# A change to a kernel

A Trainium2 kernel in Tile for eight cores. Each change is traced through the code before it is run; then its result is given, and at the end why.

## The inputs

From the reference program:

~~~python
kernel_name = 'mk_sandwich_d1_jaxref_r8_ac9704'
~~~

The reference program's inputs, by name, type and shape, before any split over the cores:

~~~text
L0_attn_x: bfloat16 [16, 512, 128]
L0_attn_Wq: bfloat16 [128, 512]
L0_attn_Wk: bfloat16 [128, 512]
L0_attn_Wv: bfloat16 [128, 512]
L0_attn_Wo: bfloat16 [512, 128]
L0_ffn_w1_w: bfloat16 [512, 128]
L0_ffn_w1_s: bfloat16 [512]
L0_ffn_w2_w: bfloat16 [512, 128]
L0_ffn_w2_s: bfloat16 [512]
L0_ffn_h1_w: bfloat16 [512, 512]
L0_ffn_h1_s: bfloat16 [512]
L0_ffn_h2_w: bfloat16 [512, 512]
L0_ffn_h2_s: bfloat16 [512]
L0_ffn_w3_w: bfloat16 [128, 512]
L0_ffn_w3_s: bfloat16 [128]
~~~

## The kernel

This version passes the check below.

~~~python
import numpy as np
import ml_dtypes
import concourse.bass as bass
import concourse.tile as tile
from concourse import mybir
BF = mybir.dt.bfloat16
F = mybir.dt.float32
AF = mybir.ActivationFunctionType
OP = mybir.AluOpType
GAMMA = 0.99
EPS = 1e-5
ACT_P = (
    (("As", 0), ("Ms", 0), ("A2", 0), ("Ms", 1)),
)
NB = 2
T = 512
def input_shard_spec():
    return {"L0_attn_x": (("core_a", "core_b", "hbm"), None, None)}
def _tables():
    p = np.arange(128)
    j = np.arange(4)
    eps2 = EPS * GAMMA ** (-2.0 * (2 * p[:, None] + 256 * (j // 2)[None, :] + (j % 2)[None, :]))
    ginv = GAMMA ** (-1.0 * (p[:, None] + 128 * j[None, :]))
    gt = np.broadcast_to(GAMMA ** np.arange(T)[None, :], (128, T))
    return np.ascontiguousarray(np.concatenate([eps2, ginv, gt], axis=1).astype(np.float32))
def kernel(tc, ins, outs):
    nc = tc.nc
    out = outs[0]
    x = ins["L0_attn_x"]
    tab_d = nc.inline_tensor(_tables(), name="ktab")
    from contextlib import ExitStack
    with ExitStack() as es:
        cp = es.enter_context(tc.sbuf_pool(name="const", bufs=1))
        wp = es.enter_context(tc.sbuf_pool(name="work", bufs=2))
        pp = es.enter_context(tc.psum_pool(name="pp", bufs=2))
        def sc_pair():
            return pp.tile([128, 1024], F, name="sc")
        def gn_bank(dt=F):
            return pp.tile([128, 512 if dt == F else 1024], dt, name="gn" if dt == F else "gnb", tag="gn", bufs=4)
        xn = cp.tile([128, NB, 2, 2, 128], BF, name="xn")
        tab = cp.tile([128, 8 + T], F, name="tab")
        wqkv = cp.tile([128, 3, 512], BF, name="wqkv")
        Wo = cp.tile([128, 4, 128], BF, name="Wo")
        xv = x.rearrange("b (h p j) d -> p b h j d", h=2, j=2)
        nc.sync.dma_start(out=xn[:, 0], in_=xv[:, 0])
        nc.scalar.dma_start(out=wqkv[:, 0], in_=ins["L0_attn_Wq"][:, :])
        nc.sync.dma_start(out=wqkv[:, 1], in_=ins["L0_attn_Wk"][:, :])
        nc.sync.dma_start(out=wqkv[:, 2], in_=ins["L0_attn_Wv"][:, :])
        nc.sync.dma_start(out=tab[:], in_=tab_d[:])
        nc.sync.dma_start(out=xn[:, 1], in_=xv[:, 1])
        raw = {}
        for n, ko, ki in (("w1", 4, 1), ("w2", 4, 1), ("h1", 4, 4), ("h2", 4, 4), ("w3", 1, 4)):
            w = cp.tile([128, ko, ki * 128], BF, name="raw_" + n)
            nc.sync.dma_start(out=w[:], in_=ins[f"L0_ffn_{n}_w"].rearrange("(k p) i -> p k i", p=128))
            sv = cp.tile([128, ko], BF, name="s_" + n)
            nc.sync.dma_start(out=sv[:], in_=ins[f"L0_ffn_{n}_s"].rearrange("(k p) -> p k", p=128))
            raw[n] = (w, sv, ko, ki)
        nc.sync.dma_start(out=Wo[:], in_=ins["L0_attn_Wo"].rearrange("(g p) d -> p g d", p=128))
        eps2 = tab[:, 0:4]
        ginv = tab[:, 4:8]
        gt = tab[:, 8:8 + T]
        eps1 = cp.tile([128, 4], F, name="eps1")
        nc.vector.memset(eps1[:], EPS)
        mhalf = cp.tile([128, 4], F, name="mhalf")
        nc.vector.memset(mhalf[:], -0.5)
        warm = cp.tile([128, 4], F, name="warm")
        nc.gpsimd.tensor_tensor(warm[:], eps1[:], mhalf[:], op=OP.pow)
        zero = cp.tile([128, 512], BF, name="zero")
        nc.vector.memset(zero[:], 0.0)
        ident = cp.tile([128, 128], BF, name="ident")
        m_le = cp.tile([128, 128], BF, name="m_le")
        m_lt = cp.tile([128, 128], BF, name="m_lt")
        m_bd = cp.tile([128, 128], BF, name="m_bd")
        for m in (ident, m_le, m_lt, m_bd):
            nc.vector.memset(m[:], 1.0)
        tri = dict(pattern=[[1, 128]], fill=0.0, base=0, channel_multiplier=-1)
        bd3 = m_bd[:].rearrange("p (b r) -> p b r", r=32)
        def build_ident():
            nc.gpsimd.affine_select(ident[:], ident[:], compare_op=OP.is_equal, **tri)
            nc.gpsimd.affine_select(m_le[:], m_le[:], compare_op=OP.is_ge, **tri)
        def build_masks():
            nc.gpsimd.affine_select(m_lt[:], m_lt[:], compare_op=OP.is_gt, **tri)
            nc.gpsimd.affine_select(bd3, bd3, pattern=[[-32, 4], [0, 32]], compare_op=OP.is_ge, fill=0.0, base=0, channel_multiplier=1)
            nc.gpsimd.affine_select(bd3, bd3, pattern=[[32, 4], [0, 32]], compare_op=OP.is_ge, fill=0.0, base=31, channel_multiplier=-1)
        wT = {}
        def prep_scale(n, k0, k1):
            w, sv, ko, ki = raw[n]
            for k in range(k0, k1):
                if n == "w2":
                    nc.vector.tensor_scalar(w[:, k], w[:, k], sv[:, k:k + 1], 0.5, op0=OP.mult, op1=OP.mult)
                else:
                    nc.vector.tensor_scalar(w[:, k], w[:, k], sv[:, k:k + 1], None, op0=OP.mult)
        def prep_tr(n, i0, per, eng):
            w, sv, ko, ki = raw[n]
            if n not in wT:
                wT[n] = cp.tile([128, ki, ko * 128], BF, name="T_" + n)
            ps = gn_bank(BF)
            for i in range(i0, i0 + per):
                for k in range(ko):
                    c = ((i - i0) * ko + k) * 128
                    nc.tensor.transpose(ps[:, c:c + 128], w[:, k, i * 128:(i + 1) * 128], ident[:])
            dst = wT[n][:, i0:i0 + per].rearrange("p a b -> p (a b)")
            if eng:
                nc.vector.tensor_copy(dst, ps[:, 0:512])
            else:
                nc.scalar.copy(dst, ps[:, 0:512])
        def all_prep():
            prep_scale("w1", 0, 4)
            prep_scale("w2", 0, 4)
            yield
            prep_tr("w1", 0, 1, 1)
            prep_scale("w3", 0, 1)
            yield
            prep_tr("w2", 0, 1, 0)
            prep_scale("h1", 0, 2)
            yield
            prep_tr("w3", 0, 4, 1)
            prep_scale("h1", 2, 4)
            yield
            for i in range(4):
                prep_tr("h1", i, 1, i % 2)
                prep_scale("h2", i, i + 1)
                yield
            for i in range(4):
                prep_tr("h2", i, 1, i % 2)
                yield
        def rstd_of(mv, eps_ap, name):
            r = wp.tile([128, 2], F, name=name)
            nc.gpsimd.tensor_tensor(r[:], mv[:, :, 1], eps_ap, op=OP.add)
            nc.gpsimd.tensor_tensor(r[:], r[:], mhalf[:, 0:2], op=OP.pow)
            return r
        def stats(src2, name):
            st = wp.tile([128, 2, 6], F, name=name + "_st")
            mv = wp.tile([128, 2, 2], F, name=name + "_mv")
            for j in range(2):
                nc.vector.bn_stats(st[:, j], src2[:, j])
            for j in range(2):
                nc.vector.bn_aggr(mv[:, j], st[:, j])
            return mv
        def normed(dst, src2, mv, r):
            for j in range(2):
                nc.vector.tensor_scalar(dst[:, j], src2[:, j], mv[:, j, 0:1], r[:, j:j + 1], op0=OP.subtract, op1=OP.mult)
        def norm_steps(src2, name, dst_view, gap):
            mv = stats(src2, name)
            r = rstd_of(mv, eps1[:, 0:2], name + "_r")
            for _ in range(gap):
                yield
            xh = wp.tile([128, 2, 128], BF, name=name + "_xh")
            normed(xh, src2, mv, r)
            if gap > 1:
                yield
            ps = gn_bank(BF)
            for j in range(2):
                nc.tensor.transpose(ps[:, j * 128:(j + 1) * 128], xh[:, j], ident[:])
            if gap:
                yield
            nc.vector.tensor_copy(dst_view, ps[:, 0:256].rearrange("d (j p) -> d j p", j=2))
        class Unit:
            def __init__(self, idx, b, h, gp, xT, oT, prev):
                self.b, self.h, self.gp, self.oT, self.prev = b, h, gp, oT, prev
                self.xT = xT[:, 256 * h:256 * h + 256]
                self.acts = ACT_P[idx % len(ACT_P)]
                self.gc = [slice((2 * gp + gl) * 128, (2 * gp + gl + 1) * 128) for gl in range(2)]
            def pT(self):
                out = []
                for w in range(2):
                    ps = gn_bank()
                    for gl in range(2):
                        nc.tensor.matmul(ps[:, gl * 256:(gl + 1) * 256], wqkv[:, w, self.gc[gl]], self.xT, start=True, stop=True, skip_group_check=True)
                    t = wp.tile([128, 512], BF, name="qk"[w] + "T", bufs=4)
                    nc.scalar.copy(t[:], ps[:])
                    out.append(t)
                self.qT, self.kT = out
            def pN(self):
                gb = ginv[:, 2 * self.h:2 * self.h + 2].unsqueeze(2).broadcast_to([128, 2, 256])
                cols = slice(self.gp * 256, self.gp * 256 + 256)
                out = []
                for w in (1, 2, 0):
                    ps = gn_bank()
                    for i in range(2):
                        nc.tensor.matmul(ps[:, i * 256:(i + 1) * 256], self.xT[:, i * 128:(i + 1) * 128], wqkv[:, w, cols], start=True, stop=True, skip_group_check=True)
                    t = wp.tile([128, 2, 256], BF, name="qkv"[w] + "n", bufs=5)
                    pv = ps[:].rearrange("p (i d) -> p i d", i=2)
                    if w == 2:
                        nc.vector.tensor_tensor(t[:], pv, gb, op=OP.mult)
                    else:
                        nc.scalar.copy(t[:], pv)
                    if w == 1:
                        self.kw = wp.tile([128, 2, 256], BF, name="kw", bufs=5)
                        nc.gpsimd.tensor_tensor(self.kw[:], t[:], gb, op=OP.mult)
                    out.append(t)
                self.kn, self.vn, self.qn = out
            def state_mm(self, ps, src, names, i, first):
                for z, (lh, rh) in enumerate(names):
                    L, R = getattr(src, lh), getattr(src, rh)
                    for gl in range(2):
                        c = slice(gl * 128, (gl + 1) * 128)
                        o = (2 * z + gl) * 128
                        nc.tensor.matmul(ps[:, o:o + 128], L[:, i, c], R[:, i, c],
                                         start=(first and z == 0 and gl == 0), stop=True, skip_group_check=True)
            def state_evac(self, dst, ps, nz):
                nc.vector.tensor_tensor(dst, ps[:, 0:nz * 256].rearrange("p (z d) -> p z d", d=128),
                                        m_bd[:].unsqueeze(1).broadcast_to([128, 2 * nz, 128]), op=OP.mult)
            def state_a(self, names, tag):
                nz = len(names)
                ps = gn_bank()
                t = wp.tile([128, 2, 2 * nz, 128], BF, name=tag)
                if self.h == 1:
                    for i in range(2):
                        self.state_mm(ps, self.prev, names, i, i == 0)
                    self.state_evac(t[:, 0], ps, nz)
                return ps, t, names
            def state_b(self, part):
                ps, t, names = part
                self.state_mm(ps, self, names, 0, self.h == 0)
                self.state_evac(t[:, 1], ps, len(names))
                return t
            def scores(self, lT, rT, strict, nm, bufs):
                t = wp.tile([128, 4, 4, 128], BF, name=nm, bufs=bufs)
                for hp in range(2):
                    ps = sc_pair()
                    for s in range(4):
                        for h in (2 * hp, 2 * hp + 1):
                            c = (h % 2) * 512 + s * 128
                            nc.tensor.matmul(ps[:, c:c + 128],
                                             lT[32 * h:32 * h + 32, s * 128:(s + 1) * 128],
                                             rT[32 * h:32 * h + 32, s * 128:(s + 1) * 128],
                                             start=True, stop=True, skip_group_check=True)
                    bv = ps[:].rearrange("p (s t) -> p s t", t=128)
                    tv = t[:, 2 * hp:2 * hp + 2].rearrange("p h s t -> p (h s) t")
                    if (nm, hp) in self.acts:
                        nc.scalar.copy(tv, bv)
                        nc.gpsimd.affine_select(tv, tv, pattern=[[0, 8], [1, 128]],
                                                compare_op=OP.is_gt if strict else OP.is_ge,
                                                fill=0.0, base=0, channel_multiplier=-1)
                    else:
                        nc.vector.tensor_tensor(tv, bv, (m_lt if strict else m_le)[:].unsqueeze(1).broadcast_to([128, 8, 128]), op=OP.mult)
                return t
            def intra(self, bank, lh, mat):
                for s in range(4):
                    gl, il = s // 2, s % 2
                    for h in range(4):
                        c0 = gl * 128 + h * 32
                        nc.tensor.matmul(bank[32 * h:32 * h + 32, s * 128:(s + 1) * 128], lh[:, il, c0:c0 + 32], mat[:, h, s],
                                         start=False, stop=True, skip_group_check=True)
            def inter_slots(self):
                return [(gl, il, slice((2 * gl + il) * 128, (2 * gl + il + 1) * 128)) for il in ((1,) if self.h == 0 else (0, 1)) for gl in range(2)]
            def inter(self, bank, S, R, first):
                for n, (gl, il, c) in enumerate(self.inter_slots()):
                    nc.tensor.matmul(bank[:, c], S[:, il, gl], R[:, c], start=(first and n == 0), stop=True, skip_group_check=True)
            def sA(self):
                self.As = self.scores(self.kT, self.qT, False, "As", 3)
            def sM(self):
                self.Ms = self.scores(self.qT, self.kT, True, "Ms", 2)
            def sA2(self):
                self.A2 = self.scores(self.qT, self.wT, False, "A2", 2)
            def cs_a(self):
                self.pCS = self.state_a((("kn", "kw"), ("qn", "vn")), "CS")
            def cs_b(self):
                t = self.state_b(self.pCS)
                self.Ss, self.Cs = t[:, :, 0:2], t[:, :, 2:4]
            def g_a(self):
                self.pG = self.state_a((("kn", "Yn"),), "Gs")
            def g_b(self):
                self.Gs = self.state_b(self.pG)
            def w_inter(self):
                self.wb = gn_bank()
                self.inter(self.wb, self.Ss, self.qT, True)
            def w_intra(self):
                self.intra(self.wb, self.kw, self.As)
                self.wT = wp.tile([128, 512], BF, name="wT")
                nc.vector.tensor_tensor(self.wT[:].rearrange("p (g t) -> p g t", g=2), self.wb[:].rearrange("p (g t) -> p g t", g=2),
                                        gt[:, self.h * 256:self.h * 256 + 256].unsqueeze(1).broadcast_to([128, 2, 256]), op=OP.mult)
            def sY(self):
                yb = gn_bank()
                for n, (gl, il, c) in enumerate(self.inter_slots()):
                    nc.tensor.matmul(yb[:, (il * 2 + gl) * 128:(il * 2 + gl + 1) * 128], self.kT[:, c], self.Cs[:, il, gl],
                                     start=(n == 0), stop=True, skip_group_check=True)
                for s in range(4):
                    gl, il = s // 2, s % 2
                    for h in range(4):
                        c0 = gl * 128 + h * 32
                        nc.tensor.matmul(yb[:, il * 256 + c0:il * 256 + c0 + 32], self.Ms[:, h, s], self.vn[:, il, c0:c0 + 32],
                                         start=False, stop=True, skip_group_check=True)
                self.Yn = wp.tile([128, 2, 256], BF, name="Yn", bufs=5)
                nc.scalar.mul(self.Yn[:].rearrange("p i d -> p (i d)"), yb[:], -1.0)
            def o_inter(self):
                self.ob = gn_bank()
                self.inter(self.ob, self.Cs, self.wT, True)
                self.inter(self.ob, self.Gs, self.qT, False)
            def o_intra(self):
                self.intra(self.ob, self.Yn, self.As)
                self.intra(self.ob, self.vn, self.A2)
                nc.scalar.copy(self.oT[:, 2 * self.gp:2 * self.gp + 2].rearrange("p g t -> p (g t)"), self.ob[:])
        def post_steps(b, h, oT, send, gap):
            if gap > 1:
                yield
            ps = gn_bank()
            for j in range(2):
                for g in range(4):
                    nc.tensor.matmul(ps[:, j * 128:(j + 1) * 128],
                                     oT[:, g].rearrange("p (t j) -> p j t", j=2)[:, j], Wo[:, g],
                                     start=(g == 0), stop=(g == 3))
            y2 = wp.tile([128, 2, 128], F, name="y2")
            nc.scalar.copy(y2[:].rearrange("p j d -> p (j d)"), ps[:, 0:256])
            yield
            mv = stats(y2, "ln2")
            r = rstd_of(mv, eps2[:, 2 * h:2 * h + 2], "ln2_r")
            for _ in range(gap):
                yield
            yl = wp.tile([128, 2, 128], BF, name="yl")
            normed(yl, y2, mv, r)
            x2 = wp.tile([128, 2, 128], F, name="x2", bufs=3)
            nc.vector.tensor_tensor(x2[:], yl[:], xn[:, b, h], op=OP.add)
            x2T = wp.tile([128, 256], BF, name="x2T")
            yield
            yield from norm_steps(x2, "ln3", x2T[:].rearrange("d (j p) -> d j p", j=2), gap)
            yield
            h0 = wp.tile([128, 4, 256], BF, name="h0")
            flat = lambda ap: ap.rearrange("p a t -> p (a t)")
            for k2 in range(2):
                p1, p2 = gn_bank(), gn_bank()
                for nm, p in (("w1", p1), ("w2", p2)):
                    for kk in range(2):
                        k = 2 * k2 + kk
                        nc.tensor.matmul(p[:, kk * 256:(kk + 1) * 256], wT[nm][:, 0, k * 128:(k + 1) * 128], x2T[:], start=True, stop=True, skip_group_check=True)
                g = wp.tile([128, 512], BF, name="gate")
                nc.scalar.activation(g[:], p1[:], AF.Tanh, scale=0.5)
                sg = wp.tile([128, 512], BF, name="silu")
                nc.vector.scalar_tensor_tensor(sg[:], g[:], 1.0, p1[:], op0=OP.add, op1=OP.mult)
                nc.vector.tensor_tensor(flat(h0[:, 2 * k2:2 * k2 + 2]), p2[:], sg[:], op=OP.mult)
                yield
            cur = h0
            for n in ("h1", "h2"):
                nx = wp.tile([128, 4, 256], BF, name="act_" + n)
                for k2 in range(2):
                    p = gn_bank()
                    for kk in range(2):
                        k = 2 * k2 + kk
                        for i in range(4):
                            nc.tensor.matmul(p[:, kk * 256:(kk + 1) * 256], wT[n][:, i, k * 128:(k + 1) * 128], cur[:, i], start=(i == 0), stop=(i == 3), skip_group_check=True)
                    nc.scalar.activation(flat(nx[:, 2 * k2:2 * k2 + 2]), p[:], AF.Gelu)
                    yield
                cur = nx
            if gap > 1:
                yield
            ps = gn_bank()
            for j in range(2):
                for i in range(4):
                    nc.tensor.matmul(ps[:, j * 128:(j + 1) * 128], cur[:, i, j * 128:(j + 1) * 128], wT["w3"][:, i],
                                     start=(i == 0), stop=(i == 3))
            y2 = wp.tile([128, 2, 128], F, name="y2")
            nc.scalar.copy(y2[:].rearrange("p j d -> p (j d)"), ps[:, 0:256])
            yield
            mv = stats(y2, "ln4")
            r = rstd_of(mv, eps1[:, 0:2], "ln4_r")
            for _ in range(gap):
                yield
            yl = wp.tile([128, 2, 128], BF, name="yl4")
            normed(yl, y2, mv, r)
            final = cp.tile([128, 2, 128], BF, name=f"final{b}{h}")
            nc.vector.tensor_tensor(final[:], yl[:], x2[:], op=OP.add)
            for _ in range(gap):
                yield
            send(2 * b + h, final)
        every = [cp.tile([128, 8, 256], BF, name=f"every{k}") for k in range(4)]
        ov = out.rearrange("(r b) (h p j) d -> p b h r (j d)", b=NB, h=2, j=2)
        def send(k, final):
            cc.remote_dma_broadcast_einops(every[k][:], final[:].rearrange("p j d -> p (j d)"), remote_sem=cc.sems[k], repeat="R p f -> S p R f")
        def store(k):
            cc.wait_inc(cc.sems[k], 16, acquire=[every[k][:]])
            for r in range(0, 8, 4):
                nc.sync.dma_start(out=ov[:, k // 2, k % 2, r:r + 4], in_=every[k][:, r:r + 4])
        xTs = [wp.tile([128, T], BF, name="xT") for _ in range(NB)]
        oTs = [wp.tile([128, 4, 256], BF, name="oT", bufs=4) for _ in range(4)]
        U = []
        for idx in range(8):
            b, h, gp = idx // 4, (idx // 2) % 2, idx % 2
            U.append(Unit(idx, b, h, gp, xTs[b], oTs[2 * b + h], U[idx - 2] if h else None))
        def ln1(b, h, gap):
            return norm_steps(xn[:, b, h], "ln1", xTs[b][:, 256 * h:256 * h + 256].rearrange("d (p j) -> d j p", j=2), gap)
        lanes = []
        def warm_pe(n):
            wm = gn_bank()
            for _ in range(n):
                nc.tensor.matmul(wm[:], zero[:, 0:128], zero[:], start=True, stop=True)
        def point(k=1):
            for _ in range(k):
                for ln in list(lanes):
                    if next(ln, "end") == "end":
                        lanes.remove(ln)
        def ln1_rest():
            for b, h in ((0, 1), (1, 0), (1, 1)):
                yield from ln1(b, h, 2)
                yield
        ET = mybir.EngineType
        with tc.collective(replica_groups=[list(range(8))], shared_outs=[e[:] for e in every], sems=4) as cc:
            with tc.manual_schedule(engines={ET.PE, ET.Activation, ET.DVE, ET.Pool}):
                build_ident()
                warm_pe(10)
                for _ in ln1(0, 0, 0):
                    pass
                build_masks()
                lanes.append(ln1_rest())
                U[0].pT()
                U[0].pN()
                point()
                U[1].pT()
                U[0].sA()
                point()
                U[1].pN()
                point()
                U[0].sM()
                point()
                U[0].cs_a()
                U[0].cs_b()
                for n in range(8):
                    if n == 0:
                        lanes.append(all_prep())
                    has1, has2 = n + 1 < 8, n + 2 < 8
                    if has1:
                        U[n + 1].sA()
                    U[n].w_inter()
                    if n > 0:
                        U[n - 1].o_inter()
                    U[n].w_intra()
                    point()
                    if n > 0:
                        U[n - 1].o_intra()
                    if n in (2, 4, 6):
                        lanes.append(post_steps((n - 2) // 4, (n // 2 - 1) % 2, oTs[n // 2 - 1], send, 2))
                    if has1:
                        U[n + 1].cs_a()
                    if has2:
                        U[n + 2].pT()
                    point()
                    if has1:
                        U[n + 1].sM()
                    U[n].sY()
                    if has1:
                        U[n + 1].cs_b()
                    point()
                    U[n].g_a()
                    point()
                    U[n].sA2()
                    point()
                    U[n].g_b()
                    if has2:
                        U[n + 2].pN()
                    point()
                U[7].o_inter()
                U[7].o_intra()
                warm_pe(6)
                lanes.append(post_steps(1, 1, oTs[3], send, 1))
                while lanes:
                    point()
                for k in range(4):
                    store(k)
~~~

## The check

Each version is built for the chip and then run in the instruction-level simulator with its race detector on. The run must end, and the outputs must be finite and agree with the reference within bounds. A version can fail by a data race, a semaphore race, a deadlock, NaN or inf, wrong values, a read of memory that it has not written, or a refusal by the build. The simulator fills memory that was never written with NaN and refuses most reads of bytes that still belong to an earlier tile. Tile gives a tile its slot at its first write; tiles of one tag take their slots in the order in which the code first writes them, while other ready work may be reordered; a deadlock over slots is found when the kernel is built.

## Change 1, to the kernel above

~~~diff
--- before.py
+++ after.py
@@ -395,6 +395,7 @@
                 yield
         ET = mybir.EngineType
         with tc.collective(replica_groups=[list(range(8))], shared_outs=[e[:] for e in every], sems=4) as cc:
+            rate = [(1, 1, 1, 1, 1, 1)] * 2 + [(1, 1, 0, 1, 0, 1)] * 6
             with tc.manual_schedule(engines={ET.PE, ET.Activation, ET.DVE, ET.Pool}):
                 build_ident()
                 warm_pe(10)
@@ -424,7 +425,7 @@
                     if n > 0:
                         U[n - 1].o_inter()
                     U[n].w_intra()
-                    point()
+                    point(rate[n][0])
                     if n > 0:
                         U[n - 1].o_intra()
                     if n in (2, 4, 6):
@@ -433,25 +434,24 @@
                         U[n + 1].cs_a()
                     if has2:
                         U[n + 2].pT()
-                    point()
+                    point(rate[n][1])
                     if has1:
                         U[n + 1].sM()
                     U[n].sY()
                     if has1:
                         U[n + 1].cs_b()
-                    point()
+                    point(rate[n][2])
                     U[n].g_a()
-                    point()
+                    point(rate[n][3])
                     U[n].sA2()
-                    point()
+                    point(rate[n][4])
                     U[n].g_b()
                     if has2:
                         U[n + 2].pN()
-                    point()
+                    point(rate[n][5])
                 U[7].o_inter()
                 U[7].o_intra()
-                warm_pe(6)
-                lanes.append(post_steps(1, 1, oTs[3], send, 1))
+                lanes.insert(0, post_steps(1, 1, oTs[3], send, 1))
                 while lanes:
                     point()
                 for k in range(4):
~~~

### Trace

1. Hunks in order.
 - Hunk 1 adds `rate`, a Python list of eight tuples: all ones for n=0 and n=1, `(1, 1, 0, 1, 0, 1)` for n=2..7. It touches no buffer.
 - Hunk 2 makes the first `point()` of each trip `point(rate[n][0])`, always 1.
 - Hunk 3 does the same for the other five points. For n≥2, indices 2 and 4 become `point(0)`. This moves lane instructions on PE, Activation, DVE and Pool, and so the life of tags `gn`, `y2`, `x2`, `x2T`, `h0`, `act_*`, `ln*`.
 - Hunk 4 removes `warm_pe(6)` (one `gn` tile, six matmuls on `zero`) and replaces `lanes.append` by `lanes.insert(0, ...)`. The order of `send` on `cc.sems[2]` and `cc.sems[3]` may move.

2. Indexing: `for n in range(8)` against 2+6 tuples, each of six entries; indices 0..5 are used. `range(0)` makes `point(0)` a no-op. This closes.

3. Does `xT` still get written before its readers? Four points precede the loop. In `ln1_rest` each shard takes five steps (two for gap 2, one after `normed`, one after the transposes, one for the copy). Point 5 is n=0's first, so the (0,1) copy lands before `U[2].pT()` in that trip. (1,0) ends at point 10 and (1,1) at point 15; n=0 and n=1 cover points 5 to 16. `U[4].pT()` is in n=2 and `U[6].pT()` in n=4. The full rate in the first two trips closes it.

4. Are all weights transposed before a post lane reads them? `all_prep` joins before point 5. Its working steps are four, then four for h1, then four for h2: twelve, at points 5 to 16. The last, `prep_tr("h2", 3, ...)`, falls on n=1's last point. The first `post_steps` joins in n=2 and reaches `wT["w1"]` on its eleventh step. The dictionary entries and every slice are written earlier, so no KeyError and no unwritten read.

5. Steps of a post lane with gap 2: 1 empty; 2 writes `y2`; 3 `ln2` stats; 4 empty; 5 `normed`, `x2`; 6 `ln3` stats; 7 empty; 8 `ln3_xh`; 9 transposes into a `gn` bank; 10 writes `x2T`; 11-12 `h0`; 13-14 h1; 15-16 h2; 17 empty; 18 second `y2`; 19 `ln4` stats; 20 empty; 21 `final`; 22 empty; 23 `send`.
 Lane D (gap 1): 1 `y2`; 2 stats; 3 `x2`; 4 stats; 5 `xh` and transposes; 6 `x2T`; 7-8 `h0`; 9-10; 11-12; 13 `y2`; 14 stats; 15 `final`; 16 `send`.

6. Spacing. Lane A joins in n=2 after the first point: 3 points there, 4 in n=3, 1 in n=4 before B joins, 8 in all. C follows B by 8. After C joins in n=6 there are 3+4=7 points. With time τ equal to A's step: B's step s is at τ=s+8, C's at s+16, D's at s+23. A's step 23 falls on n=7's last point (τ=23), so the list then is B, C, and D goes in front. Before the change the spacing was 12; now three lanes overlap.

7. Does a tag run out of slots under that overlap? A cycle needs a first write that precedes, in program order, the last access of the tile it must replace.
 - `y2`, 2 slots: A 2-5, B 10-13, A 18-21, C 18-21, D 24-26, B 26-29, C 34-37, D 36-38. C's write at 18 replaces B's, dead since 13. D at 24 replaces A's second, dead at 21. B at 26 replaces C's, dead at 21. D at 36 replaces B's, dead at 29.
 - `x2`, 3 slots: A 5-21, B 13-29, C 21-37, D 26-38. C takes the third slot and D at 26 takes A's, free after 21. Three slots suffice exactly.
 - `x2T`: first written at step 10, not at the `tile()` call: 10-12, 18-20, 26-28, D 29-31.
 - `h0`: 11-14, 19-22, 27-30, 30-33; D replaces B's.
 - `act_h1`: 13-16, 21-24, 29-32, 32-35. `act_h2`: 15-18, 23-26, 31-34, 34-36.
 - `ln2_mv`: 3-5, 11-13, 19-21, 25-26; `ln3_mv`: 6-8, 14-16, 22-24, 27-28; `ln4_mv`: 19-21, 27-29, 35-37, D 37-38, which replaces B's. `_r`, `_st`, `_xh` live within the same spans.
 - `yl`, `yl4`, `gate`, `silu` begin and end in one step. No cycle here.

8. PSUM tag `gn`, four banks from a free pool. Lane banks held over a yield are only the `ln3` transposes, step 9 to 10: τ 9-10, 17-18, 25-26, 28-29, never two together. Around point 0: `ob`, the held bank, and `p1`, `p2`: 4. Is a stretch with skipped points worse? Between points 1 and 3: `pCS`, the held bank, `yb` make 3; after `cs_b`, `pG` and the held bank. Between 3 and 5: `pG`, held, then one `pN` bank. Between 5 and the next 0: `wb`, `ob`, held. Around point 1: `pCS`, held, `p1`, `p2` make 4. Point 3 with `pG` likewise 4. In the tail no unit bank lives. Four hold.

9. PSUM bits: each lane group begins with `start=True` in its own tile. Two groups in one bank both use `start`, as in the h0 loop, but one ends before the next begins. The Trainium skill says `first_mm` clears only the bits and leaves the data, so finished halves stay. No group of another tile shares the bank.

10. `warm_pe(6)` removal: its bank had no reader, and no wait goes with it. It kept the PE clock up; no value depends on it. `post_steps(1, 1, oTs[3], ...)` starts with matmuls on `oT`, written by `U[7].o_intra()` just before on Activation; the dependency is on the tile, so Tile makes PE wait.

11. Send order. B sends at τ=31. C's step 23 is τ=39 and D's step 16 is τ=39; D runs first in that point, so k=3 goes before k=2, reversing the former order. Can a wait be met by the wrong increments? `remote_sem=cc.sems[k]` and `cc.wait_inc(cc.sems[k], 16, acquire=[every[k][:]])` give each k its own semaphore and buffer. All cores run the same order. The stores come after the `while lanes` loop, so a wait for k=2 comes after both sends have been issued; nothing in sending k=3 waits for `store(2)`. The printed lines show no dependence on order.

12. `final{b}{h}` are distinct `cp` tiles, never reused before their send. Values are the same arithmetic on the same operands.

13. Weighing: the riskiest points are `x2` with three lanes alive, closed by A's last read at 21 before D's write at 26, and the swapped sends, closed by per-k semaphores. The preparation of weights ends exactly on n=1's last point, before the thinner rate. Nothing found fails; the forecast is a pass.

Verdict before the run: it passes the check (chance of passing: 91 in 100).

### Result

The version passed the check.

## Why change 1 passed

A near version deadlocked:

~~~text
concourse.bass_interp.DeadlockException: Deadlock detected!
Tile x2_2183 (needed by I-2184, InstTensorTensor from kernel.py::314) is waiting for a slot of tag 'x2' (without tag= or offset=, a tile's tag is its name) of pool 'work' (bufs=3); all of that tag's slots are held by x2_1166, x2_1605, x2_2026.
If the tiles on a line above must be live at the same time, raise bufs= for their tag or give some of them another tag.
Core 0, ins I-2187, InstTensorScalarPtr from kernel.py::142 deadlocked waiting for instruction I-2184, InstTensorTensor from kernel.py::314 to start in instruction I-2187
[cut]
~~~

From that version to this one:

~~~diff
--- before.py
+++ after.py
@@ -396,5 +396,5 @@
         ET = mybir.EngineType
         with tc.collective(replica_groups=[list(range(8))], shared_outs=[e[:] for e in every], sems=4) as cc:
-            rate = [(1, 1, 1, 1, 1, 1)] * 2 + [(0, 1, 0, 1, 0, 1)] * 6
+            rate = [(1, 1, 1, 1, 1, 1)] * 2 + [(1, 1, 0, 1, 0, 1)] * 6
             with tc.manual_schedule(engines={ET.PE, ET.Activation, ET.DVE, ET.Pool}):
                 build_ident()
~~~

The place that decides is tag `x2`, `bufs=3`. Each lane holds its tile from `nc.vector.tensor_tensor(x2[:], yl[:], xn[:, b, h], op=OP.add)` (step 5, or step 3 with gap 1) to `nc.vector.tensor_tensor(final[:], yl[:], x2[:], op=OP.add)` (step 21, or 15).

With `(1, 1, 0, 1, 0, 1)` a trip has four points. Counted in lane A's steps, B trails by 8, C by 16 and the last lane D by 23. A holds `x2` at 5-21, B at 13-29, C at 21-37, D from 26. D takes A's slot five points after its last read.

The near line `(0, 1, 0, 1, 0, 1)` gives three points. B trails by 6, C by 12, D by 18. D's add comes at 21, the very point of A's last read, and `lanes.insert(0, ...)` runs D first. A, B and C then hold all three slots, as the message lists: `x2_1166, x2_1605, x2_2026`. I-2184 is D's add, since each lane makes one `x2` and the other three hold the slots; I-2187 is likely A's `yl4` `normed`, next on DVE, which stands before the read that would free A's slot.

Deciding rule, from the message and the given slot rule: a tile needs a free slot at its first write. In the near version the last read that frees one was written after it.

On a chip. No chip run of this version is shown, and a pass in the simulator leaves that open.

The trace in hindsight. The forecast was right, by the real cause. Steps 6 and 7 decided it: the spacings 8, 16 and 23 and the `x2` spans recount correctly.

Step 1 is false at "Hunk 4 removes `warm_pe(6)`": the diff has three hunks, and that removal is in the third.

Step 7 is false at "`_r`, `_st`, `_xh` live within the same spans": `ln3_xh` with gap 2 is written at step 8 and read by the transposes at 9, while `ln3_mv` ends at 8. The spans 8-9, 16-17, 24-25 and 28 still fit two slots.

Step 8 is false at "Lane banks held over a yield are only the `ln3` transposes": `ln1_rest` also holds a transpose bank over a yield, at points 4-5, 9-10 and 14-15. The change moves none of those points.

On step 11, the run settles the swapped send order for the simulator only.

To carry over. When a change thins the points that advance interleaved lanes, recount for each multi-step tag when the newest lane first writes and when the oldest last reads. If both fall in one point, on one engine of the manual schedule, and every other slot is held, the lane order in the list decides whether a slot is free.
